# A change to a kernel

A Trainium2 kernel in Tile for eight cores. Each change is traced through the code before it is run; then its result is given, and at the end why.

## The inputs

From the reference program:

~~~python
kernel_name = 'mk_seq_postln_d1_jaxref_r4_2e2900'
~~~

The reference program's inputs, by name, type and shape, before any split over the cores:

~~~text
L0_attn_x: bfloat16 [8, 512, 256]
L0_attn_w_q: bfloat16 [256, 256]
L0_attn_b_q: bfloat16 [256]
L0_attn_w_k: bfloat16 [256, 256]
L0_attn_b_k: bfloat16 [256]
L0_attn_w_v: bfloat16 [256, 256]
L0_attn_b_v: bfloat16 [256]
L0_attn_w_o: bfloat16 [256, 256]
L0_attn_b_o: bfloat16 [256]
L0_ffn_router_w: bfloat16 [7, 256]
L0_ffn_routing_bias: bfloat16 [7]
L0_ffn_sw1: bfloat16 [704, 256]
L0_ffn_sw2: bfloat16 [256, 704]
L0_ffn_sw3: bfloat16 [704, 256]
L0_ffn_ew1: bfloat16 [7, 704, 256]
L0_ffn_ew2: bfloat16 [7, 256, 704]
L0_ffn_ew3: bfloat16 [7, 704, 256]
~~~

## The kernel

This version passes the check below. Lines that stand in the diff are not repeated here, as marked.

~~~python
# ... lines 1 to 4 stand in the diff
I32 = mybir.dt.int32
# ... lines 6 to 11 stand in the diff
def kernel(tc, ins, outs):
    nc = tc.nc
    out = outs[0][:]
    ins = {k: v[:] for k, v in ins.items()}
    P = 128
    NE = 7
# ... lines 18 to 24 stand in the diff
        tc.psum_pool(name="one", bufs=4) as onep,
    ):
        def big(dtype=F32):
            return bigp.tile([P, 1024], F32, name="big")
        def one(dtype=F32):
            n = 512 if dtype == F32 else 1024
            return onep.tile([P, n], dtype, name="one")
        xn = cp.tile([P, 4, 256], BF16, name="xn")
        wq = cp.tile([P, 2, 256], BF16, name="wq")
        wk = cp.tile([P, 2, 256], BF16, name="wk")
        wv = cp.tile([P, 2, 256], BF16, name="wv")
        wo = cp.tile([P, 2, 256], BF16, name="wo")
        bqk = cp.tile([P, 4], BF16, name="bqk")
        bvb = cp.tile([P, 256], BF16, name="bvb")
# ... lines 39 to 84 stand in the diff
        mskq = cp.tile([P, 2], F32, name="mskq")
# ... lines 86 to 105 stand in the diff
        for k in range(2):
# ... lines 107 to 184 stand in the diff
            nc.vector.bn_stats(out=st[:], in_=src)
# ... lines 186 to 297 stand in the diff
            nc.tensor.matmul(ps[:, t * P:(t + 1) * P], lhsT=slot[:, t:t + 1].to_broadcast([P, P]), rhs=identf[:],
                             start=True, stop=True)
# ... lines 300 to 325 stand in the diff
                for jj in range(3):
                    j = half * 3 + jj
                    for w in range(2):
# ... lines 329 to 357 stand in the diff
~~~

## The check

Each version is built for the chip and then run in the instruction-level simulator with its race detector on. The run must end, and the outputs must be finite and agree with the reference within bounds. A version can fail by a data race, a semaphore race, a deadlock, NaN or inf, wrong values, a read of memory that it has not written, or a refusal by the build. The simulator fills memory that was never written with NaN and refuses most reads of bytes that still belong to an earlier tile. Tile gives a tile its slot at its first write; tiles of one tag take their slots in the order in which the code first writes them, while other ready work may be reordered; a deadlock over slots is found when the kernel is built.

## Change 1, to the kernel above

~~~diff
--- before.py
+++ after.py
@@ -1,4 +1,6 @@
+from contextlib import ExitStack
 from concourse import bass, mybir
+from concourse.libnrt import PhysicalAddress, get_dma_mask_from_physical, logical_to_physical_core_id
 AX = ("core_a", "core_b", "hbm")
 F32 = mybir.dt.float32
 BF16 = mybir.dt.bfloat16
@@ -6,6 +8,7 @@
 ACT = mybir.ActivationFunctionType
 ALU = mybir.AluOpType
 X = mybir.AxisListType.X
+ET = mybir.EngineType
 GROUPS = [list(range(8))]
 def input_shard_spec():
     return {"L0_attn_x": (AX, None, None)}
@@ -18,7 +21,6 @@
     x_d = ins["L0_attn_x"]
     with (
         tc.sbuf_pool(name="const", bufs=1) as cp,
-        tc.sbuf_pool(name="alias", bufs=1) as ap_,
         tc.sbuf_pool(name="work", bufs=2) as wp,
         tc.sbuf_pool(name="pt", bufs=4) as ptp,
         tc.psum_pool(name="big", bufs=2) as bigp,
@@ -39,46 +41,51 @@
         bob = cp.tile([P, 256], BF16, name="bob")
         rwn = cp.tile([NE, 256], BF16, name="rwn")
         rbb = cp.tile([P, NE], BF16, name="rbb")
-        wnA = ap_.tile([P, 8192], BF16, name="A")
-        wn = [wnA[0:88, i * 2048:(i + 1) * 2048].rearrange("p (j c) -> p j c", j=8) for i in range(4)]
-        wn1, wn3 = wn[0:2], wn[2:4]
-        wn2 = [cp.tile([P, 2, 768], BF16, name=f"wn2_{i}") for i in range(2)]
+        wn1 = cp.tile([88, 8, 256], BF16, name="wn1")
+        wn3 = cp.tile([88, 8, 256], BF16, name="wn3")
+        wn2 = cp.tile([P, 2, 768], BF16, name="wn2")
+        nc.vector.memset(wn2[:, :, 704:768], 0.0)
         nc.sync.dma_start(out=xn[:], in_=x_d[0].rearrange("(t p) c -> p t c", p=P))
+        nc.scalar.dma_start(out=wk[:], in_=ins["L0_attn_w_k"].rearrange("(k p) n -> p k n", p=P))
         nc.scalar.dma_start(out=wq[:], in_=ins["L0_attn_w_q"].rearrange("(k p) n -> p k n", p=P))
-        nc.scalar.dma_start(out=wk[:], in_=ins["L0_attn_w_k"].rearrange("(k p) n -> p k n", p=P))
-        nc.gpsimd.dma_start(out=bqk[:, 0:2], in_=ins["L0_attn_b_q"].rearrange("(m p) -> p m", p=P))
-        nc.gpsimd.dma_start(out=bqk[:, 2:4], in_=ins["L0_attn_b_k"].rearrange("(m p) -> p m", p=P))
+        nc.sync.dma_start(out=bqk[:, 0:2], in_=ins["L0_attn_b_q"].rearrange("(m p) -> p m", p=P))
+        nc.sync.dma_start(out=bqk[:, 2:4], in_=ins["L0_attn_b_k"].rearrange("(m p) -> p m", p=P))
         pid = nc.sync.partition_id()
         ex = ((7 - pid) * 7) // 8
-        def one_of(name):
-            return ins[name][bass.ds(ex, 1)].rearrange("o a b -> (o a) b")
-        for i in range(2):
-            nc.vector.memset(wn2[i][:, :, 704:768], 0.0)
-        for i, (n1, n3, n2) in enumerate((
-                (one_of("L0_ffn_ew1"), one_of("L0_ffn_ew3"), one_of("L0_ffn_ew2")),
-                (ins["L0_ffn_sw1"], ins["L0_ffn_sw3"], ins["L0_ffn_sw2"]))):
-            nc.sync.dma_start(out=wn1[i], in_=n1.rearrange("(j p) c -> p j c", p=88))
-            nc.sync.dma_start(out=wn3[i], in_=n3.rearrange("(j p) c -> p j c", p=88))
-            nc.sync.dma_start(out=wn2[i][:, :, 0:704], in_=n2.rearrange("(k p) i -> p k i", p=P))
+        def load_ffn(n1, n3, n2):
+            nc.sync.dma_start(out=wn1[:], in_=n1.rearrange("(j p) c -> p j c", p=88))
+            nc.sync.dma_start(out=wn3[:], in_=n3.rearrange("(j p) c -> p j c", p=88))
+            nc.sync.dma_start(out=wn2[:, :, 0:704], in_=n2.rearrange("(k p) i -> p k i", p=P))
+        with tc.If(pid == 7) as cmp:
+            load_ffn(ins["L0_ffn_sw1"], ins["L0_ffn_sw3"], ins["L0_ffn_sw2"])
+        with cmp.Else():
+            load_ffn(*(ins[k][bass.ds(ex, 1)].rearrange("o a b -> (o a) b")
+                       for k in ("L0_ffn_ew1", "L0_ffn_ew3", "L0_ffn_ew2")))
         nc.scalar.dma_start(out=wv[:], in_=ins["L0_attn_w_v"].rearrange("(k p) n -> p k n", p=P))
         nc.scalar.dma_start(out=wo[:], in_=ins["L0_attn_w_o"].rearrange("(k p) n -> p k n", p=P))
+        es = ExitStack()
+        es.enter_context(tc.manual_schedule(engines={ET.PE, ET.Activation, ET.DVE, ET.Pool}))
+        ident = cp.tile([P, P], BF16, name="ident")
+        nc.vector.memset(ident[:], 1.0)
+        nc.gpsimd.affine_select(out=ident[:], in_=ident[:], pattern=[[1, P]], compare_op=ALU.is_equal,
+                                fill=0.0, base=0, channel_multiplier=-1)
+        pidx = cp.tile([P, 1], I32, name="pidx")
+        nc.gpsimd.iota(pidx[:], pattern=[[0, 1]], base=0, channel_multiplier=1)
         nc.gpsimd.dma_start(out=bvb[:], in_=ins["L0_attn_b_v"].partition_broadcast(P))
         nc.gpsimd.dma_start(out=bob[:], in_=ins["L0_attn_b_o"].partition_broadcast(P))
         nc.gpsimd.dma_start(out=rwn[:], in_=ins["L0_ffn_router_w"])
         nc.gpsimd.dma_start(out=rbb[:], in_=ins["L0_ffn_routing_bias"].partition_broadcast(P))
-        ident = cp.tile([P, P], BF16, name="ident")
-        nc.vector.memset(ident[:], 1.0)
-        nc.gpsimd.affine_select(out=ident[:], in_=ident[:], pattern=[[1, P]], compare_op=ALU.is_equal,
-                                fill=0.0, base=0, channel_multiplier=-1)
         identf = cp.tile([P, P], F32, name="identf")
         nc.vector.tensor_copy(out=identf[:], in_=ident[:])
         ones = cp.tile([P, P], BF16, name="ones")
         nc.vector.memset(ones[:], 1.0)
+        mhalf = cp.tile([P, 1], F32, name="mhalf")
+        nc.vector.memset(mhalf[:], -0.5)
+        vaug = cp.tile([P, 4, 16, 17], BF16, name="vaug")
+        nc.vector.memset(vaug[:], 1.0)
         ut = cp.tile([P, P], BF16, name="ut")
         nc.gpsimd.affine_select(out=ut[:], in_=ones[:], pattern=[[1, P]], compare_op=ALU.is_gt,
                                 fill=0.0, base=0, channel_multiplier=-1)
-        pidx = cp.tile([P, 1], I32, name="pidx")
-        nc.gpsimd.iota(pidx[:], pattern=[[0, 1]], base=0, channel_multiplier=1)
         podd_i = cp.tile([P, 1], I32, name="podd_i")
         nc.vector.tensor_scalar(out=podd_i[:], in0=pidx[:], scalar1=4, scalar2=1,
                                 op0=ALU.arith_shift_right, op1=ALU.bitwise_and)
@@ -86,20 +93,14 @@
         nc.vector.tensor_scalar(out=mskq[:, 1:2], in0=podd_i[:], scalar1=0.25, scalar2=None, op0=ALU.mult)
         nc.vector.tensor_scalar(out=mskq[:, 0:1], in0=mskq[:, 1:2], scalar1=-1.0, scalar2=0.25,
                                 op0=ALU.mult, op1=ALU.add)
-        iota7 = cp.tile([P, 4, NE], F32, name="iota7")
-        nc.gpsimd.iota(iota7[:], pattern=[[0, 4], [1, NE]], base=0, channel_multiplier=0,
-                       allow_small_or_imprecise_dtypes=True)
-        iota7k = cp.tile([P, 4, NE], F32, name="iota7k")
-        nc.gpsimd.iota(iota7k[:], pattern=[[0, 4], [1024, NE]], base=0, channel_multiplier=0,
-                       allow_small_or_imprecise_dtypes=True)
-        islot = cp.tile([P, NE, P], F32, name="islot")
-        nc.gpsimd.iota(islot[:], pattern=[[1024, NE], [1, P]], base=0, channel_multiplier=0,
-                       allow_small_or_imprecise_dtypes=True)
-        pslot = cp.tile([P, NE], F32, name="pslot")
-        nc.gpsimd.iota(pslot[:], pattern=[[1024, NE]], base=0, channel_multiplier=1,
-                       allow_small_or_imprecise_dtypes=True)
-        mhalf = cp.tile([P, 1], F32, name="mhalf")
-        nc.vector.memset(mhalf[:], -0.5)
+        def iota_f(name, shape, pattern, base=0, cm=0):
+            t = cp.tile(shape, F32, name=name)
+            nc.gpsimd.iota(t[:], pattern=pattern, base=base, channel_multiplier=cm, allow_small_or_imprecise_dtypes=True)
+            return t
+        rev7 = iota_f("rev7", [P, NE], [[-1, NE]], base=NE)
+        iota7k = iota_f("iota7k", [P, NE], [[1024, NE]])
+        pslot = iota_f("pslot", [P, NE], [[1024, NE]], cm=1)
+        islot = iota_f("islot", [P, NE, P], [[1024, NE], [1, P]])
         bqkf = cp.tile([P, 4], F32, name="bqkf")
         nc.vector.tensor_copy(out=bqkf[:], in_=bqk[:])
         xT = cp.tile([P, 2, 512], BF16, name="xT")
@@ -107,78 +108,67 @@
             ps = one(BF16)
             for t in range(4):
                 nc.tensor.transpose(ps[:, t * P:(t + 1) * P], xn[:, t, k * P:(k + 1) * P], ident[:])
-            nc.scalar.copy(xT[:, k, :], ps[:, 0:512])
+            (nc.scalar.copy if k else nc.vector.tensor_copy)(xT[:, k, :], ps[:, 0:512])
         qeo = cp.tile([P, 2, 2, 512], BF16, name="qeo")
         kT = cp.tile([P, 2, 512], BF16, name="kT")
-        for m in range(2):
+        def k_proj(m):
             ps = one()
             for k in range(2):
                 nc.tensor.matmul(ps[:], lhsT=wk[:, k, m * P:(m + 1) * P], rhs=xT[:, k, :], start=k == 0, stop=k == 1)
             nc.scalar.activation(kT[:, m, :], ps[:], ACT.Identity, bias=bqkf[:, 2 + m:3 + m])
+        def q_proj(m):
             ps = one()
             for k in range(2):
                 nc.tensor.matmul(ps[:], lhsT=wq[:, k, m * P:(m + 1) * P], rhs=xT[:, k, :], start=k == 0, stop=k == 1)
             for par in range(2):
                 nc.vector.tensor_scalar(out=qeo[:, m, par, :], in0=ps[:], scalar1=bqkf[:, m:m + 1],
                                         scalar2=mskq[:, par:par + 1], op0=ALU.add, op1=ALU.mult)
-        vaug = cp.tile([P, 4, 16, 17], BF16, name="vaug")
-        nc.vector.memset(vaug[:], 1.0)
-        for t in range(4):
+        def v_proj(t):
             ps = one()
             for k in range(2):
                 nc.tensor.matmul(ps[:, 0:256], lhsT=xT[:, k, t * P:(t + 1) * P], rhs=wv[:, k, :], start=k == 0, stop=k == 1)
             nc.vector.tensor_tensor(out=vaug[:, t, :, 0:16], in0=ps[:, 0:256].rearrange("p (h d) -> p h d", d=16),
                                     in1=bvb[:].rearrange("p (h d) -> p h d", d=16), op=ALU.add)
         xb = cp.tile([P, 4, 256], F32, name="xb")
-        for t in range(4):
+        def xb_add(t):
             nc.gpsimd.tensor_tensor(out=xb[:, t, :], in0=xn[:, t, :], in1=bob[:], op=ALU.add)
         rwT = cp.tile([P, 2, NE], F32, name="rwT")
-        ps = one(BF16)
-        for k in range(2):
-            nc.tensor.transpose(ps[:, k * 8:k * 8 + NE], rwn[:, k * P:(k + 1) * P], ident[0:NE, 0:NE])
-        nc.vector.tensor_copy(out=rwT[:], in_=ps[:, 0:16].rearrange("p (k e) -> p k e", k=2)[:, :, 0:NE])
+        def rw_transpose():
+            ps = one(BF16)
+            for k in range(2):
+                nc.tensor.transpose(ps[:, k * 8:k * 8 + NE], rwn[:, k * P:(k + 1) * P], ident[0:NE, 0:NE])
+            nc.vector.tensor_copy(out=rwT[:], in_=ps[:, 0:16].rearrange("p (k e) -> p k e", k=2)[:, :, 0:NE])
         WN = (1408, 1408, 1536)
         stg = [cp.tile([P, n], BF16, name=f"stg{i}") for i, n in enumerate(WN)]
-        wall = [cp.tile([P, 8, n], BF16, name=f"wall{i}") for i, n in enumerate(WN)]
-        wsh = [cp.tile([P, n + 64], BF16, name=f"wsh{i}") for i, n in enumerate(WN)]
-        def w13_transpose(dst, wn):
-            for k in range(2):
-                ps = one(BF16)
-                for j in range(8):
-                    nc.tensor.transpose(ps[:, j * 88:(j + 1) * 88], wn[:, j, k * P:(k + 1) * P], ident[0:88, 0:88])
-                nc.vector.tensor_copy(out=dst[:, k * 704:(k + 1) * 704], in_=ps[:, 0:704])
-        def w2_transpose(dst, wn):
-            dv = dst[:, 0:1536].rearrange("p (j c) -> p j c", j=6)
-            for k in range(2):
-                ps = one(BF16)
-                for j in range(6):
-                    nc.tensor.transpose(ps[:, j * P:(j + 1) * P], wn[:, k, j * P:(j + 1) * P], ident[:])
-                nc.vector.tensor_copy(out=dv[:, :, k * P:(k + 1) * P],
-                                      in_=ps[:, 0:768].rearrange("p (j c) -> p j c", j=6))
-        w13_transpose(stg[0], wn1[0])
-        w13_transpose(stg[1], wn3[0])
-        w2_transpose(stg[2], wn2[0])
-        with tc.collective(replica_groups=GROUPS, shared_outs=[w[:] for w in wall], sems=3) as cc:
-            for g in range(3):
-                cc.remote_dma_broadcast_einops(wall[g][:], stg[g][:], remote_sem=cc.sems[g], repeat="R p f -> S p R f")
-            for g in range(3):
-                cc.wait_inc(cc.sems[g], 16, acquire=[wall[g][:]])
+        wall = [cp.tile([P, 8, n] if i == 2 else [P, 8 * n + 64], BF16, name=f"wall{i}") for i, n in enumerate(WN)]
+        wdst = [wall[0][:, 0:8 * 1408].rearrange("p (r f) -> p r f", r=8),
+                wall[1][:, 0:8 * 1408].rearrange("p (r f) -> p r f", r=8), wall[2][:]]
+        def w13_transpose(g, wn, k):
+            ps = one(BF16)
+            for j in range(8):
+                nc.tensor.transpose(ps[:, j * 88:(j + 1) * 88], wn[:, j, k * P:(k + 1) * P], ident[0:88, 0:88])
+            nc.vector.tensor_copy(out=stg[g][:, k * 704:(k + 1) * 704], in_=ps[:, 0:704])
+        def w2_transpose(k):
+            ps = one(BF16)
+            for j in range(6):
+                nc.tensor.transpose(ps[:, j * P:(j + 1) * P], wn2[:, k, j * P:(j + 1) * P], ident[:])
+            nc.vector.tensor_copy(out=stg[2][:].rearrange("p (j c) -> p j c", j=6)[:, :, k * P:(k + 1) * P],
+                                  in_=ps[:, 0:768].rearrange("p (j c) -> p j c", j=6))
         for i in range(2):
-            nc.vector.memset(wsh[i][:, 1408:1472], 0.0)
-        w13_transpose(wsh[0], wn1[1])
-        w13_transpose(wsh[1], wn3[1])
-        w2_transpose(wsh[2], wn2[1])
+            nc.vector.memset(wall[i][:, 8 * 1408:], 0.0)
+        ccs = ExitStack()
+        cc = ccs.enter_context(tc.collective(replica_groups=GROUPS, shared_outs=wdst, sems=3))
+        def send_w(g):
+            cc.remote_dma_broadcast_einops(wdst[g], stg[g][:], remote_sem=cc.sems[g], repeat="R p f -> S p R f")
         def wup(e, w, k, j):
-            src = wsh[w][:] if e == 0 else wall[w][:].rearrange("p r f -> p (r f)")
-            o = (0 if e == 0 else (7 - e) * 1408) + k * 704 + j * P
-            return src[:, o:o + P]
+            o = (7 - e) * 1408 + k * 704 + j * P
+            return wall[w][:, o:o + P]
         def wdn(e, j):
-            return wsh[2][:, j * 256:(j + 1) * 256] if e == 0 else wall[2][:, 7 - e, j * 256:(j + 1) * 256]
+            return wall[2][:, 7 - e, j * 256:(j + 1) * 256]
         x1 = cp.tile([P, 4, 256], F32, name="x1")
         x1b = cp.tile([P, 4, 256], BF16, name="x1b")
         x1T = cp.tile([P, 2, 512], BF16, name="x1T")
-        lgs = cp.tile([P, 4, NE], F32, name="lgs")
-        def layernorm(dst, src):
+        def ln_stats(src):
             st = wp.tile([P, 6], F32, name="st")
             mv = wp.tile([P, 2], F32, name="mv")
             rs = wp.tile([P, 1], F32, name="rs")
@@ -186,112 +176,204 @@
             nc.vector.bn_aggr(out=mv[:], in_=st[:])
             nc.vector.tensor_scalar(out=rs[:], in0=mv[:, 1:2], scalar1=1e-5, scalar2=None, op0=ALU.add)
             nc.gpsimd.tensor_tensor(out=rs[:], in0=rs[:], in1=mhalf[:], op=ALU.pow)
+            return mv, rs
+        def ln_norm(dst, src, stats):
+            mv, rs = stats
             nc.vector.tensor_scalar(out=dst, in0=src, scalar1=mv[:, 0:1], scalar2=rs[:], op0=ALU.subtract, op1=ALU.mult)
+        groups = []
         for si in (3, 2, 1, 0):
+            for m in range(2):
+                for pars in (((0,), (1,)) if si >= 2 else ((0, 1),)):
+                    for jp in range(2):
+                        groups.append((si, m, pars, jp))
+        def scores(g):
+            si, m, pars, jp = g
             n = (si + 1) * P
-            av = one()
-            for m in range(2):
-                for par in range(2):
-                    for jp in range(2):
-                        sc = big()
-                        for b in range(2):
-                            j = jp * 2 + b
-                            for ti in range(si + 1):
-                                nc.tensor.matmul(sc[:, b * 512 + ti * P:b * 512 + (ti + 1) * P],
-                                                 lhsT=kT[32 * j:32 * j + 32, m, ti * P:(ti + 1) * P],
-                                                 rhs=qeo[32 * j:32 * j + 32, m, par, si * P:(si + 1) * P],
-                                                 start=True, stop=True)
-                        pT = ptp.tile([P, 2, 512], BF16, name="pT")
-                        nc.scalar.activation(pT[:, :, 0:n], sc[:].rearrange("p (b n) -> p b n", b=2)[:, :, 0:n], ACT.Exp)
-                        nc.gpsimd.affine_select(out=pT[:, :, si * P:n], in_=pT[:, :, si * P:n],
-                                                pattern=[[0, 2], [1, P]], compare_op=ALU.is_ge, fill=0.0,
-                                                base=0, channel_multiplier=-1)
-                        for b in range(2):
-                            h = m * 8 + (jp * 2 + b) * 2 + par
-                            for ti in range(si + 1):
-                                nc.tensor.matmul(av[:, h * 17:(h + 1) * 17], lhsT=pT[:, b, ti * P:(ti + 1) * P],
-                                                 rhs=vaug[:, ti, h, :], start=ti == 0, stop=ti == si)
-            avv = av[:, 0:272].rearrange("p (h d) -> p h d", d=17)
-            rec = wp.tile([P, 16], F32, name="rec")
-            nc.vector.reciprocal(out=rec[:], in_=avv[:, :, 16])
-            o = wp.tile([P, 256], BF16, name="o")
-            nc.vector.tensor_tensor(out=o[:].rearrange("p (h d) -> p h d", d=16), in0=avv[:, :, 0:16],
-                                    in1=rec[:].unsqueeze(2).to_broadcast([P, 16, 16]), op=ALU.mult)
-            ps = one(BF16)
+            nb = n * len(pars)
+            sc = big()
+            for q, par in enumerate(pars):
+                for ti in range(si + 1):
+                    for b in range(2):
+                        j = jp * 2 + b
+                        o = b * 512 + q * n + ti * P
+                        nc.tensor.matmul(sc[:, o:o + P], lhsT=kT[32 * j:32 * j + 32, m, ti * P:(ti + 1) * P],
+                                         rhs=qeo[32 * j:32 * j + 32, m, par, si * P:(si + 1) * P], start=True, stop=True)
+            pT = ptp.tile([P, 2, 512], BF16, name="pT")
+            nc.scalar.activation(pT[:, :, 0:nb], sc[:].rearrange("p (b n) -> p b n", b=2)[:, :, 0:nb], ACT.Exp)
+            for q in range(len(pars)):
+                d = pT[:, :, q * n + si * P:(q + 1) * n]
+                nc.gpsimd.affine_select(out=d, in_=d, pattern=[[0, 2], [1, P]], compare_op=ALU.is_ge, fill=0.0,
+                                        base=0, channel_multiplier=-1)
+            return pT
+        def attn_v(g, pT, av):
+            si, m, pars, jp = g
+            n = (si + 1) * P
+            for q, par in enumerate(pars):
+                for b in range(2):
+                    h = m * 8 + (jp * 2 + b) * 2 + par
+                    for ti in range(si + 1):
+                        nc.tensor.matmul(av[:, h * 17:(h + 1) * 17], lhsT=pT[:, b, q * n + ti * P:q * n + (ti + 1) * P],
+                                         rhs=vaug[:, ti, h, :], start=ti == 0, stop=ti == si)
+        oh = cp.tile([P, 4, NE], BF16, name="oh")
+        pm = cp.tile([P, 4], F32, name="pm")
+        slot = cp.tile([P, 4], F32, name="slot")
+        pf = cp.tile([P, 4, NE * P], BF16, name="pf")
+        ORDER = (3, 2, 1, 0)
+        def tail_steps(si, av):
+            st = {}
+            def s0():
+                avv = av[:, 0:272].rearrange("p (h d) -> p h d", d=17)
+                rec = wp.tile([P, 16], F32, name="rec")
+                nc.vector.reciprocal(out=rec[:], in_=avv[:, :, 16])
+                st["o"] = o = wp.tile([P, 256], BF16, name="o")
+                nc.vector.tensor_tensor(out=o[:].rearrange("p (h d) -> p h d", d=16), in0=avv[:, :, 0:16],
+                                        in1=rec[:].unsqueeze(2).to_broadcast([P, 16, 16]), op=ALU.mult)
+            def s1():
+                ps = one(BF16)
+                for k in range(2):
+                    nc.tensor.transpose(ps[:, k * P:(k + 1) * P], st["o"][:, k * P:(k + 1) * P], ident[:])
+                st["oT"] = oT = wp.tile([P, 256], BF16, name="oT")
+                nc.vector.tensor_copy(out=oT[:], in_=ps[:, 0:256])
+            def s2():
+                ps = one()
+                for k in range(2):
+                    nc.tensor.matmul(ps[:, 0:256], lhsT=st["oT"][:, k * P:(k + 1) * P], rhs=wo[:, k, :], start=k == 0, stop=k == 1)
+                r = wp.tile([P, 256], F32, name="r")
+                nc.vector.tensor_tensor(out=r[:], in0=ps[:, 0:256], in1=xb[:, si, :], op=ALU.add)
+                st["r"], st["ln"] = r, ln_stats(r[:])
+            def s3():
+                ln_norm(x1[:, si, :], st["r"][:], st["ln"])
+                nc.gpsimd.tensor_copy(out=x1b[:, si, :], in_=x1[:, si, :])
+            def s4():
+                ps = one()
+                for k in range(2):
+                    nc.tensor.transpose(ps[:, k * P:(k + 1) * P], x1[:, si, k * P:(k + 1) * P], identf[:])
+                st["xTf"] = xTf = wp.tile([P, 256], F32, name="xTf")
+                nc.vector.tensor_copy(out=xTf[:], in_=ps[:, 0:256])
+                nc.scalar.copy(x1T[:, :, si * P:(si + 1) * P], ps[:, 0:256].rearrange("p (k t) -> p k t", k=2))
+            def s5():
+                ps = one()
+                for k in range(2):
+                    nc.tensor.matmul(ps[:, 0:NE], lhsT=st["xTf"][:, k * P:(k + 1) * P], rhs=rwT[:, k, :], start=k == 0, stop=k == 1)
+                lg = wp.tile([P, NE], F32, name="lg")
+                nc.vector.tensor_tensor(out=lg[:], in0=ps[:, 0:NE], in1=rbb[:], op=ALU.add)
+                nc.vector.tensor_scalar(out=lg[:], in0=lg[:], scalar1=-50.0, scalar2=50.0, op0=ALU.max, op1=ALU.min)
+                st["pr"] = pr = wp.tile([P, NE], F32, name="pr")
+                nc.scalar.activation(pr[:], lg[:], ACT.Exp, scale=-1.0)
+            def s6():
+                pr = st["pr"]
+                nc.vector.tensor_scalar(out=pr[:], in0=pr[:], scalar1=1.0, scalar2=None, op0=ALU.add)
+                nc.vector.reciprocal(out=pr[:], in_=pr[:])
+                nc.vector.tensor_reduce(out=pm[:, si:si + 1], in_=pr[:], axis=X, op=ALU.max)
+                key = wp.tile([P, NE], F32, name="key")
+                nc.vector.scalar_tensor_tensor(out=key[:], in0=pr[:], scalar=pm[:, si:si + 1], in1=rev7[:],
+                                               op0=ALU.is_ge, op1=ALU.mult)
+                kmax = wp.tile([P, 1], F32, name="kmax")
+                nc.vector.tensor_reduce(out=kmax[:], in_=key[:], axis=X, op=ALU.max)
+                nc.vector.tensor_scalar(out=oh[:, si, :], in0=rev7[:], scalar1=kmax[:], scalar2=None, op0=ALU.is_equal)
+            def s7():
+                ps = one()
+                for t2 in ORDER[:ORDER.index(si)]:
+                    nc.tensor.matmul(ps[:, 0:NE], lhsT=ones[:], rhs=oh[:, t2, :], start=t2 == 3, stop=False)
+                nc.tensor.matmul(ps[:, 0:NE], lhsT=ut[:], rhs=oh[:, si, :], start=si == 3, stop=True)
+                sv = wp.tile([P, NE], F32, name="sv")
+                nc.vector.tensor_tensor(out=sv[:], in0=ps[:, 0:NE], in1=iota7k[:], op=ALU.add)
+                nc.vector.tensor_tensor(out=sv[:], in0=sv[:], in1=oh[:, si, :], op=ALU.mult)
+                nc.vector.tensor_reduce(out=slot[:, si:si + 1], in_=sv[:], axis=X, op=ALU.add)
+                nc.vector.tensor_scalar(out=pf[:, si, :], in0=islot[:].rearrange("p e r -> p (e r)"),
+                                        scalar1=slot[:, si:si + 1], scalar2=None, op0=ALU.is_equal)
+            return [s0, s1, s2, s3, s4, s5, s6, s7]
+        k_proj(0)
+        q_proj(0)
+        fill = [lambda t=t: v_proj(t) for t in range(4)]
+        fill += [lambda: k_proj(1), lambda: q_proj(1)]
+        for t in ORDER:
+            xb_add(t)
+        for g, wn in ((0, wn1), (1, wn3)):
+            fill += [lambda g=g, wn=wn, k=k: w13_transpose(g, wn, k) for k in range(2)] + [lambda g=g: send_w(g)]
+        fill += [lambda k=k: w2_transpose(k) for k in range(2)] + [lambda: send_w(2), rw_transpose]
+        fill += [lambda t=t: xb_add(t) for t in ORDER]
+        LAG = 2
+        pend, tails, avs = {}, [], {}
+        for i in range(len(groups) + LAG):
+            if i < len(groups):
+                pend[i] = scores(groups[i])
+            due = [f for w, f in tails if w <= i]
+            tails = [(w, f) for w, f in tails if w > i]
+            for f in due:
+                f()
+            for _ in range(2 if i < 5 else 1):
+                if fill:
+                    fill.pop(0)()
+            if i == 6:
+                rw_transpose()
+            if i >= LAG:
+                g = groups[i - LAG]
+                si = g[0]
+                if si not in avs:
+                    avs[si] = one()
+                attn_v(g, pend.pop(i - LAG), avs[si])
+                if i - LAG + 1 == len(groups) or groups[i - LAG + 1][0] != si:
+                    steps = tail_steps(si, avs[si])
+                    steps[0]()
+                    if si:
+                        tails += [(i + w, f) for w, f in zip((1, 2, 3, 4, 5, 6, 7), steps[1:])]
+                    else:
+                        last = steps[1:]
+        for w, f in tails:
+            f()
+        for g in range(3):
+            cc.wait_inc(cc.sems[g], 16, acquire=[wdst[g]])
+        ccs.close()
+        gsh = cp.tile([P, 6, 512], BF16, name="gsh")
+        def shared_up(j, c0, c1):
+            n = c1 - c0
+            hp = [one(), one()]
+            for w in range(2):
+                for k in range(2):
+                    nc.tensor.matmul(hp[w][:, 0:n], lhsT=wup(0, w, k, j), rhs=x1T[:, k, c0:c1], start=k == 0, stop=k == 1)
+            th = wp.tile([P, 512], F32, name="th")
+            nc.scalar.activation(th[:, 0:n], hp[0][:, 0:n], ACT.Tanh, scale=0.5)
+            nc.vector.scalar_tensor_tensor(out=th[:, 0:n], in0=th[:, 0:n], scalar=1.0, in1=hp[0][:, 0:n],
+                                           op0=ALU.add, op1=ALU.mult)
+            nc.vector.tensor_tensor(out=gsh[:, j, c0:c1], in0=th[:, 0:n], in1=hp[1][:, 0:n], op=ALU.mult)
+        xsp = [big(), big()]
+        def gather(t):
             for k in range(2):
-                nc.tensor.transpose(ps[:, k * P:(k + 1) * P], o[:, k * P:(k + 1) * P], ident[:])
-            oT = wp.tile([P, 256], BF16, name="oT")
-            nc.vector.tensor_copy(out=oT[:], in_=ps[:, 0:256])
-            ps = one()
-            for k in range(2):
-                nc.tensor.matmul(ps[:, 0:256], lhsT=oT[:, k * P:(k + 1) * P], rhs=wo[:, k, :], start=k == 0, stop=k == 1)
-            r = wp.tile([P, 256], F32, name="r")
-            nc.vector.tensor_tensor(out=r[:], in0=ps[:, 0:256], in1=xb[:, si, :], op=ALU.add)
-            layernorm(x1[:, si, :], r[:])
-            nc.gpsimd.tensor_copy(out=x1b[:, si, :], in_=x1[:, si, :])
-            ps = one()
-            for k in range(2):
-                nc.tensor.transpose(ps[:, k * P:(k + 1) * P], x1[:, si, k * P:(k + 1) * P], identf[:])
-            xTf = wp.tile([P, 256], F32, name="xTf")
-            nc.vector.tensor_copy(out=xTf[:], in_=ps[:, 0:256])
-            nc.vector.tensor_copy(out=x1T[:, :, si * P:(si + 1) * P], in_=ps[:, 0:256].rearrange("p (k t) -> p k t", k=2))
-            ps = one()
-            for k in range(2):
-                nc.tensor.matmul(ps[:, 0:NE], lhsT=xTf[:, k * P:(k + 1) * P], rhs=rwT[:, k, :], start=k == 0, stop=k == 1)
-            nc.vector.tensor_tensor(out=lgs[:, si, :], in0=ps[:, 0:NE], in1=rbb[:], op=ALU.add)
-        def t47(nm, dt=F32):
-            return cp.tile([P, 4, NE], dt, name=nm)
+                for h0, h1 in ((0, 512), (512, 896)):
+                    nc.tensor.matmul(xsp[k][:, h0:h1], lhsT=x1b[:, t, k * P:(k + 1) * P], rhs=pf[:, t, h0:h1],
+                                     start=t == 3, stop=t == 0)
+        gather(3)
+        last[0]()
+        gather(2)
+        last[1]()
+        shared_up(0, P, 512)
+        last[2]()
+        shared_up(1, P, 512)
+        last[3]()
+        shared_up(2, P, 512)
+        last[4]()
+        shared_up(3, P, 512)
+        last[5]()
+        last[6]()
+        shared_up(4, P, 512)
+        gather(1)
+        shared_up(5, P, 512)
+        gather(0)
+        xs = cp.tile([P, 2, NE * P], BF16, name="xs")
+        nc.vector.tensor_copy(out=xs[:, 0, :], in_=xsp[0][:, 0:896])
+        nc.scalar.copy(xs[:, 1, :], xsp[1][:, 0:896])
         def t4(nm):
             return cp.tile([P, 4], F32, name=nm)
-        nc.vector.tensor_scalar(out=lgs[:], in0=lgs[:], scalar1=-50.0, scalar2=50.0, op0=ALU.max, op1=ALU.min)
-        exl = t47("exl")
-        nc.scalar.activation(exl[:], lgs[:], ACT.Exp, scale=-1.0)
-        pr = t47("pr")
-        nc.vector.tensor_scalar(out=pr[:], in0=exl[:], scalar1=1.0, scalar2=None, op0=ALU.add)
-        nc.vector.reciprocal(out=pr[:], in_=pr[:])
-        pm = t4("pm")
-        nc.vector.tensor_reduce(out=pm[:], in_=pr[:], axis=X, op=ALU.max)
-        lt = t47("lt")
-        nc.vector.tensor_tensor(out=lt[:], in0=pr[:], in1=pm[:].unsqueeze(2).to_broadcast([P, 4, NE]), op=ALU.is_lt)
-        cand = t47("cand")
-        nc.vector.scalar_tensor_tensor(out=cand[:], in0=lt[:], scalar=64.0, in1=iota7[:], op0=ALU.mult, op1=ALU.add)
-        idx = t4("idx")
-        nc.vector.tensor_reduce(out=idx[:], in_=cand[:], axis=X, op=ALU.min)
-        oh = t47("oh", BF16)
-        nc.vector.tensor_tensor(out=oh[:], in0=iota7[:], in1=idx[:].unsqueeze(2).to_broadcast([P, 4, NE]), op=ALU.is_equal)
-        psr = one()
-        for t in range(4):
-            for t2 in range(t):
-                nc.tensor.matmul(psr[:, t * 8:t * 8 + NE], lhsT=ones[:], rhs=oh[:, t2, :], start=t2 == 0, stop=False)
-            nc.tensor.matmul(psr[:, t * 8:t * 8 + NE], lhsT=ut[:], rhs=oh[:, t, :], start=t == 0, stop=True)
-        sv = t47("sv")
-        nc.vector.tensor_tensor(out=sv[:], in0=psr[:, 0:32].rearrange("p (t e) -> p t e", e=8)[:, :, 0:NE], in1=iota7k[:], op=ALU.add)
-        nc.vector.tensor_tensor(out=sv[:], in0=sv[:], in1=oh[:], op=ALU.mult)
-        slot = t4("slot")
-        nc.vector.tensor_reduce(out=slot[:], in_=sv[:], axis=X, op=ALU.add)
-        pc = t4("pc")
+        pc, tw, itw, ca, cb = t4("pc"), t4("tw"), t4("itw"), t4("ca"), t4("cb")
+        for j in range(6):
+            shared_up(j, 0, P)
         nc.vector.tensor_scalar(out=pc[:], in0=pm[:], scalar1=1e-8, scalar2=1.0 - 1e-8, op0=ALU.max, op1=ALU.min)
-        tw = t4("tw")
         nc.vector.tensor_scalar(out=tw[:], in0=pc[:], scalar1=0.5, scalar2=1e-8, op0=ALU.add, op1=ALU.add)
         nc.vector.tensor_scalar(out=tw[:], in0=tw[:], scalar1=0.5, scalar2=2.0, op0=ALU.max, op1=ALU.min)
-        itw = t4("itw")
         nc.vector.reciprocal(out=itw[:], in_=tw[:])
-        ca = t4("ca")
-        nc.vector.tensor_scalar(out=ca[:], in0=itw[:], scalar1=0.5, scalar2=None, op0=ALU.mult)
-        cb = t4("cb")
+        nc.vector.tensor_scalar(out=ca[:], in0=itw[:], scalar1=0.25, scalar2=None, op0=ALU.mult)
         nc.vector.tensor_tensor(out=cb[:], in0=itw[:], in1=pc[:], op=ALU.mult)
-        pf = cp.tile([P, 4, NE * P], BF16, name="pf")
-        for t in range(4):
-            nc.vector.tensor_scalar(out=pf[:, t, :], in0=islot[:].rearrange("p e r -> p (e r)"), scalar1=slot[:, t:t + 1],
-                                    scalar2=None, op0=ALU.is_equal)
-        xs = cp.tile([P, 2, NE * P], BF16, name="xs")
-        for k in range(2):
-            for h0, h1 in ((0, 512), (512, 896)):
-                ps = one()
-                for t in range(4):
-                    nc.tensor.matmul(ps[:, 0:h1 - h0], lhsT=x1b[:, t, k * P:(k + 1) * P], rhs=pf[:, t, h0:h1],
-                                     start=t == 0, stop=t == 3)
-                nc.vector.tensor_copy(out=xs[:, k, h0:h1], in_=ps[:, 0:h1 - h0])
         sbc = cp.tile([P, 512], F32, name="sbc")
         ps = one()
         for t in range(4):
@@ -300,26 +382,16 @@
         nc.vector.tensor_copy(out=sbc[:], in_=ps[:])
         pb = cp.tile([P, NE, 512], BF16, name="pb")
         for e in range(NE):
-            nc.vector.tensor_scalar(out=pb[:, e, :], in0=sbc[:], scalar1=pslot[:, e:e + 1], scalar2=None, op0=ALU.is_equal)
-        gsh = cp.tile([P, 6, 512], BF16, name="gsh")
-        for j in range(6):
-            hp = big()
-            for w in range(2):
-                for k in range(2):
-                    nc.tensor.matmul(hp[:, w * 512:(w + 1) * 512], lhsT=wup(0, w, k, j), rhs=x1T[:, k, :],
-                                     start=k == 0, stop=k == 1)
-            s = wp.tile([P, 512], BF16, name="s")
-            nc.scalar.activation(s[:], hp[:, 0:512], ACT.Silu)
-            nc.vector.tensor_tensor(out=gsh[:, j, :], in0=s[:], in1=hp[:, 512:1024], op=ALU.mult)
+            nc.gpsimd.tensor_scalar(out=pb[:, e, :], in0=sbc[:], scalar1=pslot[:, e:e + 1], scalar2=None, op0=ALU.is_equal)
         sh = cp.tile([P, 4, 256], F32, name="sh")
-        for t in range(4):
+        def shared_down(t):
             ps = one()
             for j in range(6):
                 nc.tensor.matmul(ps[:, 0:256], lhsT=gsh[:, j, t * P:(t + 1) * P], rhs=wdn(0, j), start=j == 0, stop=j == 5)
             nc.vector.scalar_tensor_tensor(out=sh[:, t, :], in0=ps[:, 0:256], scalar=ca[:, t:t + 1], in1=x1[:, t, :],
                                            op0=ALU.mult, op1=ALU.add)
         ys = cp.tile([P, NE, 256], BF16, name="ys")
-        for e in range(NE):
+        def routed_up(e):
             g = wp.tile([P, 6, P], BF16, name="g")
             for half in range(2):
                 hp = big()
@@ -329,29 +401,61 @@
                         for k in range(2):
                             nc.tensor.matmul(hp[:, w * 512 + jj * P:w * 512 + (jj + 1) * P], lhsT=wup(e + 1, w, k, j),
                                              rhs=xs[:, k, e * P:(e + 1) * P], start=k == 0, stop=k == 1)
-                s = wp.tile([P, 512], BF16, name="s")
-                nc.scalar.activation(s[:, 0:384], hp[:, 0:384], ACT.Silu)
+                s = wp.tile([P, 384], BF16, name="s")
+                nc.scalar.activation(s[:], hp[:, 0:384], ACT.Silu)
                 nc.vector.tensor_tensor(out=g[:, half * 3:half * 3 + 3, :].rearrange("p j t -> p (j t)"),
-                                        in0=s[:, 0:384], in1=hp[:, 512:896], op=ALU.mult)
+                                        in0=s[:], in1=hp[:, 512:896], op=ALU.mult)
+            return g
+        def routed_down(e, g):
             ps = one()
             for j in range(6):
                 nc.tensor.matmul(ps[:, 0:256], lhsT=g[:, j, :], rhs=wdn(e + 1, j), start=j == 0, stop=j == 5)
-            nc.vector.tensor_copy(out=ys[:, e, :], in_=ps[:, 0:256])
+            nc.scalar.copy(ys[:, e, :], ps[:, 0:256])
+        gp = None
+        for e in range(NE):
+            g = routed_up(e)
+            if e < 4:
+                shared_down(3 - e)
+            if gp is not None:
+                routed_down(e - 1, gp)
+            gp = g
+        routed_down(NE - 1, gp)
         fin = cp.tile([P, 4, 256], BF16, name="fin")
-        for t in range(4):
-            ps = one()
-            for e in range(NE):
-                nc.tensor.matmul(ps[:, 0:256], lhsT=pb[:, e, t * P:(t + 1) * P], rhs=ys[:, e, :], start=e == 0, stop=e == NE - 1)
-            r2 = wp.tile([P, 256], F32, name="r2")
-            nc.vector.scalar_tensor_tensor(out=r2[:], in0=ps[:, 0:256], scalar=cb[:, t:t + 1], in1=sh[:, t, :],
-                                           op0=ALU.mult, op1=ALU.add)
-            layernorm(fin[:, t, :], r2[:])
-        every = ap_.tile([P, 8192], BF16, name="A")[:].rearrange("p (r f) -> p r f", r=8)
-        with tc.collective(replica_groups=GROUPS, shared_outs=[every], sems=1) as cc:
-            cc.remote_dma_broadcast_einops(every, fin[:].rearrange("p t c -> p (t c)"), remote_sem=cc.sems[0],
-                                           repeat="R p f -> S p R f")
-            cc.wait_inc(cc.sems[0], 16, acquire=[every])
-        of = out.rearrange("b (t p) c -> p b t c", p=P)
-        for r0, eng in ((0, nc.sync), (4, nc.scalar)):
-            for r in range(r0, r0 + 4):
-                eng.dma_start(out=of[:, r], in_=every[:, r, :].rearrange("p (t c) -> p t c", t=4))
+        every = cp.tile([P, 4, 8, 256], BF16, name="every")
+        with tc.collective(replica_groups=GROUPS, shared_outs=[every[:]], sems=4) as co:
+            def send(t):
+                for arm in tc.SwitchCoreId([ET.Pool], n=256):
+                    rank = arm.logical % 8
+                    if rank == 0:
+                        if t == 0:
+                            co.wait_entry_barrier(synchronizes=[])
+                        co.wait_inc(co.sems[t], 7 * 4, acquire=[every[:, t]])
+                        continue
+                    src = arm.pa.phys
+                    dst = logical_to_physical_core_id(arm.logical - rank, arm.node_id_4 & 1, trn_type="TRN2")
+                    mask = get_dma_mask_from_physical(src, dst)
+                    engs = [b for b in range(16) if mask >> b & 1]
+                    pa = PhysicalAddress.from_phys(dst)
+                    co.remote_dma(every[:, t, rank, :], fin[:, t, :], remote_sem=co.sems[t], pid=pa.pnc, routing_id=pa.rid,
+                                  dma_engine_mask=sum(1 << b for b in engs[:4]))
+            prev = None
+            for t in range(4):
+                ps = one()
+                for e in range(NE):
+                    nc.tensor.matmul(ps[:, 0:256], lhsT=pb[:, e, t * P:(t + 1) * P], rhs=ys[:, e, :], start=e == 0, stop=e == NE - 1)
+                r2 = wp.tile([P, 256], F32, name="r2")
+                nc.vector.scalar_tensor_tensor(out=r2[:], in0=ps[:, 0:256], scalar=cb[:, t:t + 1], in1=sh[:, t, :],
+                                               op0=ALU.mult, op1=ALU.add)
+                ln = ln_stats(r2[:])
+                if prev is not None:
+                    ln_norm(fin[:, t - 1, :], *prev)
+                    send(t - 1)
+                prev = (r2[:], ln)
+            ln_norm(fin[:, 3, :], *prev)
+            send(3)
+        es.close()
+        of = out.rearrange("b (t p) c -> p t b c", p=P)
+        with tc.If(pid == 0):
+            for t in range(4):
+                nc.sync.dma_start(out=of[:, t, 0], in_=fin[:, t, :])
+                nc.sync.dma_start(out=of[:, t, 1:8], in_=every[:, t, 1:8, :])
~~~

### Trace

1. Hunks in order.
 - Header: new imports and `ET`; the `alias` pool goes.
 - Loads: `wn1`, `wn3`, `wn2` become single tiles, filled under `tc.If(pid == 7)` / `Else`.
 - Manual schedule on PE, Activation, DVE and Pool; constants move; `rev7` replaces `iota7`.
 - Projections and transposes become functions; `wsh` goes; `wall[0..1]` gain 64 columns; the first collective is opened through `ccs`.
 - Attention is pipelined with `LAG = 2`, `fill` and `tails`.
 - Router works per tile; gather accumulates into `xsp`; shared FFN uses Tanh; routed FFN is staggered.
 - Final collective sends four chunks to rank 0, and only pid 0 stores.

2. Weight placement. `ex = ((7 - pid) * 7) // 8` gives 49//8=6 for pid 0, 21//8=2 for pid 4, 7//8=0 for pid 6. Slot r therefore holds expert 6-r, and pid 7 sends the shared weights. `o = (7 - e) * 1408 + ...` gives slot 7 for e=0 (shared) and slot 0 for e=7 (expert 6). These agree.

3. Does `wup` overrun? For e=0, k=1, j=5 the offset is 9856+704+640=11200, ending at 11328. The tile has 8*1408+64=11328 columns, and `nc.vector.memset(wall[i][:, 8 * 1408:], 0.0)` fills the last 64. Elsewhere the 64 surplus columns fall in received data and are finite. They meet zero rows of the down weights, because `wn2[:, :, 704:768]` is zeroed and then transposed.

4. Order of the pipelined producers. There are 8+8+4+4=24 groups and 26 trips. Trips 0-4 pop two fills, later ones a single fill.
 - i=0: v0, v1. i=1: v2, v3. i=2: `k_proj(1)`, `q_proj(1)`, then `attn_v(groups[0])`. All of `vaug` is written.
 - Group 4 is the first with m=1; its scores run at i=4, after i=2.
 - `rw_transpose` runs at i=6 and again at i=10; `s5` of si=3 is at i=14.
 - `xb_add` runs before the loop and again from i=11. `s2` of si=3 runs at i=11 before that fill, so it reads the early write. The second write repeats the same values and is ordered after the read.

5. Tails. si=3 ends at i=9 (steps at 10-16), si=2 at i=17 (18-24), si=1 at i=21 (22-28). The remainder for 26-28 runs in order after the loop, and si=0 goes into `last`. `s7` of each si reads only its own `oh` slice and those of earlier members of `ORDER`; its first matmul has start at `t2 == 3`, or at `si == 3` when alone. Slots are numbered in the new token order, and `pf`, `sbc` and `pb` all use the same `slot`.

6. Can slots deadlock under in-order engines? PSUM is 2 big tiles of two banks plus 4 of one: eight banks. One `av` lives long while other `one` tiles come and go; slots come from a free pool, so three remain. `shared_up` holds two, released by its own DVE work. `sc` is read by the Exp issued next. `xsp` takes both big slots only after all scores, and the `xs` copies precede `routed_up`. `pT` has at most three live of four. For `g`, `r2`, `mv` and `rs` two are live and two exist; each third allocation follows the last reader of the first. No cycle forms.

7. PSUM banks and accumulation. In `scores`, b=0 uses row tile 2jp and bank 0, b=1 uses row tile 2jp+1 and bank 1; `q` keeps the same row tile. So row tiles never share a bank, the case the Trainium skill's PSUM page warns about. Largest column for si=1 is 512+256+128+128=1024, which fits. `attn_v` completes each head's group before the next `start`, so clearing the bank's bits loses no sum. `gather` keeps one group per bank from t=3 to t=0, with nothing else in those banks. In `s4`, DVE and ACT both read one `ps`; Tile serializes a same-bank pair of two engines within a tensor.

8. Arithmetic. `rev7` is 7..1, so the maximum of `(pr >= pm) * rev7` picks the lowest index on a tie, as the old `idx` minimum did. `(tanh(h/2)+1)*h` is twice silu(h), and `ca` falls from 0.5 to 0.25 accordingly. `last[0..6]` covers s1 to s7 before `gather(0)`. `shared_up(j, P, 512)` reads only tiles 1-3 of `x1T`, and the 0:P part follows later.

9. Operands. `scalar_tensor_tensor` on `th` takes one PSUM input. The Pool operations `tensor_scalar` on `sbc` and `tensor_copy` on `x1b` touch SBUF only.

10. Space. Large constant tiles: inputs, weights and raw FFN about 19 KB, `stg` 8704, `wall` 69888, `every` 16384, the rest bringing the sum to about 178,000 bytes. `wp` doubled is about 17,500 and `pT` 8192. Near 203,700 bytes against about 212,800, about 9 KB spare, so it fits.

11. First collective. Sends run at i=4, 6 and 9, each after its `stg` transposes; the three waits for 16 precede every `wup`/`wdn`. Pool stands behind sends until their `stg` copies are done and peers are ready, and readiness needs no later Pool work of this core that the printed lines show.

12. Last collective. Ranks 1-7 send chunk t into `every[:, t, rank]` on four engines, and rank 0 waits `7 * 4` on `co.sems[t]`. Four engines each posting one give 28, one semaphore per chunk, so no other increment meets the wait. The mask must hold at least four bits; that function is not printed. Could a send precede rank 0's readiness? `wait_entry_barrier` is explicit only in the rank-0 arm; the others rely on `remote_dma` for it. The Trainium skill does not say, so this stays a risk. Rank 0's waits depend on nothing from its own later work, so no circular wait arises.

13. Output. `of[:, t, 1:8]` reads `every[:, t, 1:8, :]` after acquire; batch 0 comes from `fin`. The unwritten `every[:, t, 0]` is never read. Dimensions p, t, b, c match. Cores 1-7 store nothing, whereas formerly every core stored all. Whether their copies are compared is not in the printed lines; if so, they would hold unwritten data.

14. Weighing. No certain fault emerges from the local code. The riskiest new access is the remote write into `every`; `co.wait_inc(co.sems[t], 7 * 4, acquire=[every[:, t]])` closes its read side. The entry barrier per arm and the store on core 0 only remain as doubts. The forecast is a pass, with moderate confidence.

Verdict before the run: it passes the check (chance of passing: 71 in 100).

### Result

The version passed the check.

## Why change 1 passed

A near version read memory that it had not written, or went out of bounds:

~~~text
concourse.bass_interp.WorkerFailure: Worker process crashed during simulation: 1 (exit code 1), 2 (exit code 1), 3 (exit code 1), 5 (exit code 1), 6 (exit code 1), 8 (exit code 1)
Worker 1 raised RuntimeError: Attempt to read data for sbuf tensor xb_190 (id: 36) accessed memory that's uninitialized
(The other workers' errors are in this exception's `raised`, and on stderr.)
~~~

From that version to this one:

~~~diff
--- before.py
+++ after.py
@@ -288,4 +288,6 @@
         fill = [lambda t=t: v_proj(t) for t in range(4)]
         fill += [lambda: k_proj(1), lambda: q_proj(1)]
+        for t in ORDER:
+            xb_add(t)
         for g, wn in ((0, wn1), (1, wn3)):
             fill += [lambda g=g, wn=wn, k=k: w13_transpose(g, wn, k) for k in range(2)] + [lambda g=g: send_w(g)]
@@ -304,4 +306,6 @@
                 if fill:
                     fill.pop(0)()
+            if i == 6:
+                rw_transpose()
             if i >= LAG:
                 g = groups[i - LAG]
~~~

The pass holds at the first read of `xb`. The eight groups of `si == 3` end at trip i=9, because the last has index 7 and `LAG = 2`. `steps[1:]` then run from i=10, so `s2` with `in1=xb[:, si, :]` runs at i=11.

Each trip runs `for f in due:` before `fill.pop(0)()`. `fill` holds 20 entries: ten go in trips 0 to 4, then one per trip. The entry `xb_add(3)` is the seventeenth and goes at i=11, just after that read. What saves the read is the added loop `for t in ORDER:` with `xb_add(t)`, which writes all four slices before the main loop.

The near version lacks those lines, and its message names `xb_190` as uninitialized. This fits the slice `xb[:, 3, :]`, although the message gives neither slice nor instruction. The other slices were safe: `s2` for si=2 runs at i=19, after the last fill at i=14.

The added `rw_transpose` at i=6 closes no gap visible here: `fill` runs it at i=10, and `s5` first reads `rwT` at i=14. The deciding rule is the check's: a version fails by a read of memory that it has not written. Tile takes its dependencies from the code's order, so a write coded after the read cannot feed it.

The trace in hindsight. Step 4 decided it: it placed `s2` of si=3 at i=11, before that trip's fill, and found the early `xb_add`. Its counts recompute: 24 groups, 26 trips, `rw_transpose` at 6 and 10. 

Step 6 argued from a free pool of slots, and the build's success bears it out. Step 11 left readiness, and step 12 the mask function and entry barrier, to code not printed. Step 13 left open which cores' copies are compared. The pass shows the simulator and check accepted these; it settles nothing about the chip. In steps 11 and 12 the waits only declare a count and by themselves hold no engine: this core's later reads and writes of the acquired buffers wait for it.

To carry over. When producers move into a queue drained one per trip, compute for each consumer the trip of its first read and the trip of the matching pop. Within one trip, check whether the loop body runs consumers before it pops.
